# A change to a kernel

A Trainium2 kernel in raw Bass. Each change is traced through the code before it is run; then its result is given, and at the end why.

## The inputs

From the reference program:

~~~python
kernel_name = 'mk_decoder_postln_d4_seqx_r4_43de13'
~~~

The reference program's inputs, by name, type and shape:

~~~text
x: float32 [2, 1024, 256]
ctx_1024: float32 [2, 154, 256]
mask_1xSxS2_ff0: float32 [1, 1024, 154]
L0_attn_Wq: float32 [256, 256]
L0_attn_Wk: float32 [256, 256]
L0_attn_Wv: float32 [256, 256]
L0_attn_Wb: float32 [256, 4]
L0_attn_conv_q: float32 [256, 1, 4]
L0_attn_conv_k: float32 [256, 1, 4]
L0_attn_conv_v: float32 [256, 1, 4]
L0_attn_g: float32 [64]
L0_attn_Wo: float32 [256, 256]
L0_xattn_Wq: float32 [256, 256]
L0_xattn_bq: float32 [256]
L0_xattn_Wk: float32 [256, 16]
L0_xattn_bk: float32 [16]
L0_xattn_Wv: float32 [256, 16]
L0_xattn_bv: float32 [16]
L0_xattn_Wo: float32 [256, 256]
L0_xattn_bo: float32 [256]
L0_ffn_index_b: int32 [512]
L0_ffn_index_t: int32 [512]
L0_ffn_sw1: float32 [128, 256]
L0_ffn_sb1: float32 [128]
L0_ffn_sw2: float32 [128, 256]
L0_ffn_sb2: float32 [128]
L0_ffn_sw3: float32 [256, 128]
L0_ffn_sb3: float32 [256]
L0_ffn_s_ln_g: float32 [128]
L0_ffn_s_ln_b: float32 [128]
L0_ffn_sg_w: float32 [1, 256]
L0_ffn_sg_b: float32 [1]
L0_ffn_eg_w: float32 [8, 256]
L0_ffn_eg_b: float32 [8]
L0_ffn_exp_bias: float32 [8]
L0_ffn_ew1: float32 [8, 128, 256]
L0_ffn_eb1: float32 [8, 128]
L0_ffn_ew2: float32 [8, 128, 256]
L0_ffn_eb2: float32 [8, 128]
L0_ffn_ew3: float32 [8, 256, 128]
L0_ffn_eb3: float32 [8, 256]
L0_ffn_sel_ln_g: float32 [128]
L0_ffn_sel_ln_b: float32 [128]
L1_attn_W_dq: float32 [256, 64]
L1_attn_W_uq: float32 [64, 256]
L1_attn_q_ln_g: float32 [64]
L1_attn_q_ln_b: float32 [64]
L1_attn_W_dkv: float32 [256, 64]
L1_attn_W_ukv: float32 [64, 512]
L1_attn_kv_ln_g: float32 [64]
L1_attn_kv_ln_b: float32 [64]
L1_attn_W_o: float32 [256, 256]
L1_xattn_kernel_q: float32 [1, 1, 256, 256]
L1_xattn_kernel_k: float32 [1, 1, 256, 256]
L1_xattn_kernel_v: float32 [1, 1, 256, 256]
L1_xattn_bias_q: float32 [256]
L1_xattn_bias_k: float32 [256]
L1_xattn_bias_v: float32 [256]
L1_ffn_w_gate: float32 [1024, 256]
L1_ffn_w_up: float32 [1024, 256]
L1_ffn_w_down: float32 [256, 1024]
L2_attn_W_qkv: float32 [768, 256]
L2_attn_W_out: float32 [256, 256]
L2_xattn_Wq: float32 [256, 256]
L2_xattn_bq: float32 [256]
L2_xattn_Wk: float32 [256, 256]
L2_xattn_bk: float32 [256]
L2_xattn_Wv: float32 [256, 256]
L2_xattn_bv: float32 [256]
L2_xattn_Wo: float32 [256, 256]
L2_xattn_bo: float32 [256]
L2_ffn_wqkv: float32 [2, 256, 1536]
L2_ffn_q_scale: float32 [2, 64]
L2_ffn_k_scale: float32 [2, 64]
L2_ffn_wo: float32 [2, 512, 256]
L2_ffn_ln_g: float32 [2, 256]
L2_ffn_ln_b: float32 [2, 256]
L2_ffn_w1: float32 [2, 256, 1364]
L2_ffn_b1: float32 [2, 1364]
L2_ffn_w2: float32 [2, 682, 256]
L2_ffn_b2: float32 [2, 256]
L3_attn_W_in: float32 [256, 1024]
L3_attn_conv_w: float32 [512, 1, 4]
L3_attn_conv_b: float32 [512]
L3_attn_W_out: float32 [512, 256]
L3_xattn_Wq: float32 [256, 256]
L3_xattn_bq: float32 [256]
L3_xattn_Wkv: float32 [256, 512]
L3_xattn_bkv: float32 [512]
L3_xattn_Wo: float32 [256, 256]
L3_xattn_bo: float32 [256]
L3_ffn_Wg: float32 [8, 256]
L3_ffn_W1: float32 [8, 256, 1024]
L3_ffn_b1: float32 [8, 1024]
L3_ffn_W2: float32 [8, 1024, 256]
L3_ffn_b2: float32 [8, 256]
~~~

## The kernel

This version passes the check below. Parts that the changes do not touch are left out, as marked.

~~~python
from contextlib import ExitStack, contextmanager
import numpy as np
import concourse.bass as bass
from concourse import mybir
F32 = mybir.dt.float32
BF16 = mybir.dt.bfloat16
I32 = mybir.dt.int32
U32 = mybir.dt.uint32
ALU = mybir.AluOpType
ACT = mybir.ActivationFunctionType
AX = mybir.AxisListType.X
P = 128
B = 2
S = 1024
D = 256
DC = D // P
TOK = B * S
NT = TOK // P
# ... lines 19 to 51 left out
def setup(nc, K, w):
    K.late_count += 16 * 2
    with phase(nc, K.sems, "loaded ones_set masks_set") as (block, s):
        @block.sync
        def _(sp):
            sp.dma_start(K.XT[0][:], w["xT"]).then_inc(s["loaded"], 16)
            sp.dma_start(K.ctxT[:], w["ctxT"]).then_inc(K.late, 16)
            sp.dma_start(K.Xtok[:], w["xtok"]).then_inc(K.late, 16)
            sp.wait_ge(s["loaded"], 16 * (1 + len(K.ahead)))
        @block.scalar
        def _(act):
            for dst, src in K.ahead:
                act.dma_start(dst, src).then_inc(s["loaded"], 16)
        @block.gpsimd
        def _(pool):
# ... lines 67 to 69 left out
            def select(out, op, base, pattern, mult, fill=0.0, src=None):
                return pool.affine_select(out=out, in_=out if src is None else src, compare_op=op, fill=fill,
                                          base=base, pattern=pattern, channel_multiplier=mult)
# ... lines 73 to 89 left out
def finish(nc, K, wt, src, n_k, bias=None, relu=False, weights_at=None, w=None):
# ... lines 91 to 179 left out
        def _(pool):
            for t in range(NT) if bias is not None else ():
                pool.tensor_tensor(K.Xtok[:, t, :], K.Xtok[:, t, :], bias, ALU.add).then_inc(s["biased"], 1)
# ... lines 183 to 205 left out
    K.cur = 1 - K.cur
# ... lines 207 to 214 left out
        def _(sp):
            for dst, src in K.ahead:
                sp.dma_start(dst, src).then_inc(K.late, 16)
# ... lines 218 to 295 left out
    K.cur = 1 - K.cur
def project(nc, K, es, n_m, n_k, wt, src, evac_act, evac_dve, n_blk=NB, loads=(), late=(), width=lambda j: BLK, weights_at=None):
# ... lines 298 to 301 left out
        def _(sp):
            for dst, srcd in loads:
                sp.dma_start(dst, srcd).then_inc(s["loaded"], 16)
            if weights_at is not None:
                sp.wait_ge(K.late, weights_at)
            for dst, srcd in late:
                sp.dma_start(dst, srcd).then_inc(K.late, 16)
# ... lines 309 to 341 left out
        def _(sp):
            for dst, src in pairs[0::2]:
                sp.dma_start(dst, src).then_inc(s["loaded"], 16)
            for dst, src in later:
                sp.dma_start(dst, src).then_inc(K.late, 16)
            if pairs:
                sp.wait_ge(s["loaded"], 16 * len(pairs))
        @block.scalar
        def _(act):
            for dst, src in pairs[1::2]:
                act.dma_start(dst, src).then_inc(s["loaded"], 16)
# ... lines 353 to 355 left out
        def _(sp):
            sp.wait_ge(K.late, K.late_count)
# ... lines 358 to 406 left out
        Wq, Wk, Wv, _, bq, bk, bv, _ = early_single(K)
# ... lines 408 to 428 left out
def ctx_values(nc, K, V, Wv, bias_row, relu, live=True):
    with phase(nc, K.sems, "done summed") as (block, s):
        @block.tensor
        def _(pe):
            for n in range(2 * B):
                b, kt = divmod(n, 2)
                for k in range(DC):
                    last = pe.matmul(K.bank[n][:, 0:D], K.ctxT[:, k, b, kt * P:(kt + 1) * P], Wv[:, k, :], start=(k == 0), stop=(k == DC - 1))
                last.then_inc(s["done"], 1)
# ... lines 438 to 459 left out
        Wq, Wk, Wv, _, bq, bk, bv, _ = early_single(K)
# ... lines 461 to 475 left out
            def _(sp):
                issue_ffn_weights(sp, K, w)
# ... lines 478 to 486 left out
            def _(act):
                for n in range(2 * NB):
                    act.wait_ge(s["done"], n + 1)
                    j, kt = divmod(n, 2)
                    act.activation(ST[:, kt, j * BLK:(j + 1) * BLK], K.bank[n][:], ACT.Relu, scale=float(D) ** -0.5).then_inc(s["relued"], 1)
            @block.vector
            def _(dve):
                for n in range(2 * NB):
                    dve.wait_ge(s["relued"], n + 1)
                    j, kt = divmod(n, 2)
                    st = ST[:, kt, j * BLK:(j + 1) * BLK]
                    dve.tensor_tensor(st, st, maskT[:, kt, (j % 2) * BLK:(j % 2 + 1) * BLK], ALU.add)
# ... lines 499 to 511 left out
def inner(ap, n):
    return ap.unsqueeze(2).broadcast_to((ap.shape[0], ap.shape[1], n))
def cross_attention(nc, K, w, pre, scale, alibi=False):
# ... lines 515 to 726 left out
        K.experts_ahead = ()
# ... lines 728 to 765 left out
            def _(pool):
                pool.memset(PT[:, :, 1, :], 0.0).then_inc(s["zeroed"], 1)
# ... lines 768 to 851 left out
        def _(sp):
            for dst, src in K.ahead:
                sp.dma_start(dst, src).then_inc(K.late, 16)
# ... lines 855 to 868 left out
        def _(act):
            act.wait_ge(s["stats_done"], 1)
            act.activation(st[:, :, 8:9], st[:, :, 1:2], ACT.Sqrt, bias=K.eps[:, 0:1]).then_inc(s["std_done"], 1)
            for t in range(NT):
                act.wait_ge(s["turned"], t + 1)
                act.activation(xo[:, :, t * P:(t + 1) * P], K.bank[t % 4][:, 0:D].rearrange("p (c k) -> p c k", c=2), ACT.Copy).then_inc(s["std_done"], 1)
# ... lines 875 to 884 left out
    K.cur = 1 - K.cur
# ... lines 886 to 891 left out
def L3_attn(nc, K, w):
    with ExitStack() as es:
        Wout = sbuf(es, nc, "Wout", [P, L3A_M, D])
        Y = sbuf(es, nc, "Y", [P, L3A_M, TOK])
        with ExitStack() as inside:
# ... lines 897 to 903 left out
            with phase(nc, K.sems, "padded done gated h_done tap0_done tap1_done tap2_done conv_done silu_done") as (block, s):
                @block.sync
                def _(sp):
                    sp.dma_start(Wout[:], w["L3a_Wout"]).then_inc(K.late, 16)
# ... lines 908 to 921 left out
                def _(pool):
                    pool.memset(H[:, :, :, 0:TAPS - 1], 0.0).then_inc(s["padded"], 1)
                @block.scalar
                def _(act):
# ... lines 926 to 930 left out
                    def silu(n):
                        m, j = steps[n]
                        act.wait_ge(s["conv_done"], n + 1)
                        act.activation(Y[:, m, j * BLK:(j + 1) * BLK], acc[:, n % 6, :], ACT.Silu).then_inc(s["silu_done"], 1)
                    def tap0(n):
                        m, j = steps[n]
                        b, o = divmod(j * BLK, S)
                        act.wait_ge(s["h_done"], n + 1)
# ... lines 939 to 953 left out
                def _(dve):
                    def gate(n):
# ... lines 956 to 958 left out
                        dve.tensor_tensor(H[:, m, b, TAPS - 1 + o:TAPS - 1 + o + BLK], K.bank[2 * (n % 4)][:], sg[:, n % 4, :], ALU.mult).then_inc(s["h_done"], 1)
# ... lines 960 to 966 left out
                    for r in range(ROUNDS + 1):
# ... lines 968 to 970 left out
                        if r >= 1:
                            dve.wait_ge(s["h_done"], 2 * r)
# ... lines 973 to 976 left out
EXPERTS = 8
INTER = 1024
IC = INTER // P
EW = DC * INTER
SLOT_TILES = (2 * TOK + EXPERTS * (P - 1)) // P
ROUND = 1.5 * 2.0 ** 23
def L3_ffn_layout(i):
    W1, W2 = np.asarray(i["L3_ffn_W1"]), np.asarray(i["L3_ffn_W2"])
    b1 = np.asarray(i["L3_ffn_b1"]).reshape(EXPERTS * IC, P).T
    return {"L3f_Wg": rows(np.asarray(i["L3_ffn_Wg"]).T), "L3f_W1": np.stack([rows(a) for a in W1]), "L3f_W2": np.stack([rows(a) for a in W2]),
            "L3f_b1": np.ascontiguousarray(b1), "L3f_b2": np.asarray(i["L3_ffn_b2"])}
def number_experts(nc, K, es, dst, n):
    ints = sbuf(es, nc, "ints", [P, n], I32)
    with phase(nc, K.sems, "counted") as (block, s):
        @block.gpsimd
        def _(pool):
            pool.iota(ints[:], pattern=[[1, n]], base=0, channel_multiplier=0).then_inc(s["counted"], 1)
        @block.vector
        def _(dve):
            dve.wait_ge(s["counted"], 1)
            dve.tensor_copy(dst, ints[:])
class Room:
    def __init__(self, *areas):
        self.areas = [[a, 0, a.shape[1]] for a in areas]
    def take(self, form, n, dt=F32, **sizes):
# ... lines 1002 to 1010 left out
    K.expert_life = ExitStack()
    K.expert_W1 = sbuf(K.expert_life, nc, "W1", [P, EXPERTS * EW])
    K.expert_W2 = None
    K.experts_ahead = tuple(range(EARLY_EXPERTS))
def issue_expert(eng, K, w, part, e):
    if part == 0:
        eng.dma_start(K.expert_W1[:, e * EW:(e + 1) * EW].rearrange("p (k n) -> p k n", k=DC), w["L3f_W1"][e]).then_inc(K.weights_in, 16)
    else:
        eng.dma_start(K.expert_W2[:, e * EW:(e + 1) * EW].rearrange("p (m n) -> p m n", m=IC), w["L3f_W2"][e]).then_inc(K.weights_in, 16)
# ... lines 1020 to 1026 stand in the diff
        hold_experts(nc, K)
# ... lines 1028 to 1034 stand in the diff
        with ExitStack() as kept:
            W1 = K.expert_W1
            W2 = sbuf(kept, nc, "W2", [P, EXPERTS * IC * D])
            K.expert_W2 = W2
# ... lines 1039 to 1046 stand in the diff
            gathered = [s["gathered0"], s["gathered1"], s["gathered2"], s["gathered3"]]
            Y = sbuf(inside, nc, "y_of_token", [P, NT, 2, D])
            gT = sbuf(inside, nc, "gatesT", [EXPERTS, NT, P])
# ... lines 1050 to 1062 stand in the diff
                    ins = pe.transpose(K.bank[t // GT][0:EXPERTS, (t % GT) * P:(t % GT + 1) * P], gates_sum[:, t, :], K.ident[:])
                    if t % GT == GT - 1:
                        ins.then_inc(s["turned"], 1)
                for t in range(NT):
                    pe.wait_ge(s["turned_out"], t // GT + 1)
# ... lines 1068 to 1071 left out
            def _(dve):
# ... lines 1073 to 1076 left out
                def normalise(k):
# ... lines 1078 to 1081 left out
                    for t in groups[k]:
                        last = dve.tensor_scalar(K.Xtok[:, t, :], K.Xtok[:, t, :], st[:, t, 0:1], st[:, t, 8:9], ALU.subtract, ALU.mult)
                    last.then_inc(s["normed"], 1)
                add_bias(0)
# ... lines 1086 to 1092 stand in the diff
                                                     op0=ALU.mult, op1=ALU.add)
                        dve.drain()
                    for t in tiles:
                        dve.bn_stats(st[:, t, 2:8], K.Xtok[:, t, :])
                    dve.drain()
                    for t in tiles:
                        last = dve.bn_aggr(st[:, t, 0:2], st[:, t, 2:8])
                    last.then_inc(s["stats_done"], 1)
                    if k + 2 < len(groups):
                        add_bias(k + 2)
                    normalise(k)
# ... lines 1104 to 1109 stand in the diff
                    act.wait_ge(s["stats_done"], k + 1)
                    v = st[:, k * GT:(k + 1) * GT]
                    act.activation(v[:, :, 8:9], v[:, :, 1:2], ACT.Sqrt, bias=K.eps[:, 0:1]).then_inc(s["std_done"], 1)
            @block.sync
# ... lines 1114 to 1129 stand in the diff
        atf = left.take("p (t e) -> p t e", NT * 8, e=8)
        one = left.take("p (i t e) -> p i t e", 2 * NT * EXPERTS, i=2, e=EXPERTS)
        gates = left.take("p (i t e) -> p i t e", 2 * NT * EXPERTS, i=2, e=EXPERTS)
        chosen = left.take("p (t e) -> p t e", NT * EXPERTS, e=EXPERTS)
        upto = left.take("p (i t e) -> p i t e", 3 * NT * EXPERTS, i=3, e=EXPERTS)
        tiles = left.take("p (i e) -> p i e", 4 * EXPERTS, i=4)
        sl = left.take("p (a i t) -> p a i t", 3 * 2 * NT, a=3, i=2)
        passed = left.take("p (g e) -> p g e", SLOT_TILES * EXPERTS, e=EXPERTS)
        found = left.take("p (i g) -> p i g", 3 * SLOT_TILES, i=3)
# ... lines 1139 to 1142 left out
        with phase(nc, K.sems, names) as (block, s):
            @block.sync
            def _(sp):
                sp.dma_start(x_rows.rearrange("(t p) d -> p t d", p=P), K.Xtok[:]).then_inc(s["x_stored"], 16)
                for e in range(EARLY_EXPERTS if ready else 0, EXPERTS):
                    issue_expert(sp, K, w, 0, e)
                for e in range(EXPERTS):
                    issue_expert(sp, K, w, 1, e)
                sp.dma_start(b1[:], w["L3f_b1"]).then_inc(weights_in, 16)
                sp.wait_ge(s["x_stored"], 16)
# ... lines 1153 to 1160 stand in the diff
                for t in range(NT):
                    for k in range(DC):
                        ins = pe.matmul(K.bank[0][:, t * EXPERTS:(t + 1) * EXPERTS], xT[:, k, t * P:(t + 1) * P], Wg[:, k, :], start=(k == 0), stop=(k == DC - 1))
# ... lines 1164 to 1172 left out
                ins.then_inc(s["found"], 1)
            @block.scalar
            def _(act):
                act.wait_ge(s["ready"], 1)
                act.activation(ew[:, 1, :], ew[:, 0, :], ACT.Exp).then_inc(s["exp_done"], 1)
            @block.vector
            def _(dve):
# ... lines 1180 to 1186 stand in the diff
                step(dve.tensor_copy, L[:], K.bank[0][:, 0:NT * EXPERTS].rearrange("p (t e) -> p t e", e=EXPERTS))
                for t in range(NT):
                    dve.max(top[:, t, :], L[:, t, :])
# ... lines 1190 to 1192 left out
                dve.tensor_tensor(ew[:, 0, :], top[:, :, 1], top[:, :, 0], ALU.subtract).then_inc(s["ready"], 1)
# ... lines 1194 to 1229 left out
                step(dve.tensor_tensor, end, end, total, ALU.subtract)
                step(dve.tensor_tensor, end, end, middle(first, NT), ALU.add)
                step(dve.tensor_tensor, end, end, K.bank[5][:, 0:NT * EXPERTS].rearrange("p (t e) -> p t e", e=EXPERTS), ALU.add)
                for i in range(2):
                    dve.tensor_tensor(one[:, i], one[:, i], end, ALU.mult)
                dve.drain()
# ... lines 1236 to 1242 stand in the diff
                step(dve.tensor_scalar, hi, hi, ROUND, None, ALU.subtract)
                step(dve.scalar_tensor_tensor, lo, hi, -float(P), sl[:, 0], ALU.mult, ALU.add)
                flat = lambda v: v.rearrange("p i t -> p (i t)")
                dve.tensor_tensor(lo_hot, middle(num[:], PAIRS), inner(flat(lo), P), ALU.is_equal)
# ... lines 1247 to 1257 stand in the diff
                for i, width in enumerate((EW, IC)):
                    step(dve.tensor_scalar, found[:, i], found[:, 2], float(width), None, ALU.mult)
# ... lines 1260 to 1268 stand in the diff
        free = Room(early(K, 1280, EARLY - 1280), K.ctxT[:].rearrange("p c b n -> p (c b n)"))
        Xg = free.take("p (q d) -> p q d", 3 * D, q=3)
        XgT = free.take("p (q k t) -> p q k t", 3 * DC * P, q=3, k=DC)
        HT = K.XT[1].rearrange("p c t -> p (c t)")[:, 0:3 * INTER].rearrange("p (q m t) -> p q m t", q=3, m=IC)
# ... lines 1273 to 1299 stand in the diff
                    return pe.value_load(w_at[0:1, 0, bass.ds(i * 3 + q, 1)], min_val=0, max_val=(EXPERTS - 1) * EW)
                def turn_x(i, q):
                    pe.wait_ge(gathered[q], i * 16 + 16)
                    pe.wait_ge(s["x_out"], i * 3 + q + 1)
                    for k in range(DC):
                        ins = pe.transpose(K.bank[7][:, k * P:(k + 1) * P], Xg[:, q, k * P:(k + 1) * P], K.ident[:])
                    ins.then_inc(s["x_turned"], 1)
                def up(i, q):
                    pe.wait_ge(s["x_out"], i * 3 + q + 2)
                    pe.wait_ge(s["w_set"], i * 3 + q + 1)
                    for part in range(2):
                        pe.wait_ge(s["gelu_done"], i * 6 + 2 * q + part + 1)
# ... lines 1312 to 1315 left out
                        ins.then_inc(s["h_done"], 1)
                def down(i, q, at):
                    pe.wait_ge(s["y_out"], i * 3 + q + 3)
                    for c in range(IC):
                        if c % HALF == 0:
                            pe.wait_ge(s["gelu_done"], i * 6 + 2 * q + c // HALF + 7)
                        ins = pe.matmul(K.bank[6][:, 0:D], HT[:, q, c, :], W2[:, bass.ds(at + c * D, D)], start=(c == 0), stop=(c == IC - 1))
                    ins.then_inc(s["down_done"], 1)
# ... lines 1324 to 1333 left out
                pe.wait_ge(weights_in, 16 * (2 * EXPERTS + 1))
# ... lines 1335 to 1340 left out
            def _(dve):
                dve.sem_inc(s["x_out"], 1)
                dve.sem_inc(s["y_out"], 3)
                def x_out(i, q):
                    dve.wait_ge(s["x_turned"], i * 3 + q + 1)
                    dve.tensor_copy(XgT[:, q], K.bank[7][:, 0:D].rearrange("p (k t) -> p k t", k=DC)).then_inc(s["x_out"], 1)
                def weights(i, q):
                    at = dve.value_load(w_at[0:1, 1, bass.ds(i * 3 + q, 1)], min_val=0, max_val=(EXPERTS - 1) * IC)
                    dve.tensor_scalar(bt[:, q], b1[:, bass.ds(at, IC)], 0.0, None, ALU.add).then_inc(s["b_set"], 1)
                    at = dve.value_load(w_at[0:1, 0, bass.ds(i * 3 + q, 1)], min_val=0, max_val=(EXPERTS - 1) * EW)
                    dve.wait_ge(s["h_done"], i * 6 + 2 * q + 2)
                    dve.tensor_scalar(W1t, W1[:, bass.ds(at, EW)], 0.0, None, ALU.add).then_inc(s["w_set"], 1)
                def tile(i, q, ahead):
                    if ahead >= 2:
                        nq, ni = (q + 2) % 3, (i if q < 1 else i + 1)
# ... lines 1356 to 1362 stand in the diff
                weights(0, 0)
                x_out(0, 1)
                weights(0, 1)
                with dve.Fori(0, TURNS - 1) as i:
# ... lines 1367 to 1371 left out
            def _(act):
                act.sem_inc(s["gelu_done"], 6)
                act.sem_inc(s["down_done"], 3)
                act.sem_inc(s["h_done"], 2)
                with act.Fori(0, TURNS) as i:
                    for q in range(3):
                        act.wait_ge(s["down_done"], i * 3 + q + 1)
                        act.wait_ge(s["b_set"], i * 3 + q + 1)
                        for part in range(2):
                            act.wait_ge(s["h_done"], i * 6 + 2 * q + part + 3)
# ... lines 1382 to 1384 left out
                            ins.then_inc(s["gelu_done"], 1)
# ... lines 1386 to 1391 left out
    K.held = ExitStack()
    K.held_W = [sbuf(K.held, nc, f"W{n}", [P, INNER * D // P]) for n in "gud"]
# ... lines 1394 to 1396 left out
def L1_ffn(nc, K, w):
    xT = K.XT[K.cur]
# ... lines 1399 to 1404 left out
            def _(sp):
                issue_ffn_weights(sp, K, w)
    W = K.held_W
    with ExitStack() as es:
# ... lines 1409 to 1491 left out
                def _(pool):
                    pool.memset(minus_round[:], -ROUND).then_inc(s["constant"], 1)
                    pool.memset(plus_round[:], ROUND).then_inc(s["constant"], 1)
        Wg, Wu = (Wq[i][:].rearrange("p (c n) -> p c n", c=DC) for i in range(2))
# ... lines 1496 to 1499 left out
        with phase(nc, K.sems, names) as (block, s):
# ... lines 1501 to 1504 left out
            T = sbuf(es, nc, "h_scaled", [P, 2, INNER])
# ... lines 1506 to 1556 left out
                def step(t):
                    act.wait_ge(s["scale_done"], t + 1)
                    if t >= 2:
                        act.wait_ge(s["hq_done"], t - 1)
                    act.activation(T[:, t % 2, :], H[:, t % 2, :], ACT.Identity, bias=plus_round[:, 0:1], scale=inv[:, t % 4:t % 4 + 1]).then_inc(s["stepped"], 1)
# ... lines 1562 to 1591 left out
                    dve.tensor_tensor(H[:, t % 2, :], both(2), G[:, t % 2, :], ALU.mult).then_inc(s["h_done"], 1)
# ... lines 1593 to 1616 left out
    K.held = None
# ... lines 1618 to 1620 left out
def L2_attn(nc, K, w):
    xT = K.XT[K.cur]
# ... lines 1623 to 1642 left out
                def _(sp):
                    sp.dma_start(Wo[:], w["L2a_Wo"]).then_inc(K.late, 16)
# ... lines 1645 to 1739 left out
                def _(pool):
                    for n in range(steps):
                        t, c = divmod(n, DC)
                        if n >= 2:
                            pool.wait_ge(s["attn_done"], 2 * (n - 1))
                        pool.tensor_tensor(Qh[:, n % 2], middle(QT[:, c, t * P:(t + 1) * P], HALF), inner(in_half[:], P), ALU.mult).then_inc(s["q_spread"], 1)
# ... lines 1746 to 1773 left out
    with phase(nc, K.sems, "step") as (block, s):
# ... lines 1775 to 1846 left out
def feature_ln_rows(nc, K, J, n, halves_, src, dst, g, b, late=()):
# ... lines 1848 to 1853 left out
        def _(sp):
            for dst, src_ in late:
                sp.dma_start(dst, src_).then_inc(K.late, 16)
        @block.gpsimd
        def _(pool):
            pool.memset(std[:], 0.0).then_inc(s["prepared"], 1)
            pool.memset(wide[:], 0.0).then_inc(s["prepared"], 1)
            pool.wait_ge(s["prepared"], 2)
            pool.tensor_copy(wide[:, n - 1:n], J[:, 0:1]).then_inc(s["prepared"], 1)
# ... lines 1863 to 1933 left out
        def _(pool):
            for par in range(2):
                pool.memset(V[:, par].rearrange("p c t k -> p (c t k)"), 0.0).then_inc(s["zeroed"], 1)
        @block.tensor
        def _(pe):
            for t in range(NT):
                if t >= 8:
                    pe.wait_ge(s["act_out"] if t % 2 == 0 else s["dve_out"], (t - 8) // 2 + 1)
                pe.matmul(K.bank[t % 8][:, 0:D], cT[:, t * P:(t + 1) * P], ukv[:, D:2 * D], start=True, stop=True).then_inc(s["done"], 1)
        @block.scalar
        def _(act):
            act.wait_ge(s["zeroed"], 2)
            for t in range(0, NT, 2):
                act.wait_ge(s["done"], t + 1)
                act.activation(heads(V[:, 0, :, t, :], 0), heads(product(t), 0), ACT.Copy)
                act.activation(heads(V[:, 1, :, t, :], 1), heads(product(t), 1), ACT.Copy).then_inc(s["act_out"], 1)
        @block.vector
        def _(dve):
            dve.wait_ge(s["zeroed"], 2)
            for t in range(1, NT, 2):
                dve.wait_ge(s["done"], t + 1)
                dve.tensor_copy(heads(V[:, 0, :, t, :], 0), heads(product(t), 0))
                dve.tensor_copy(heads(V[:, 1, :, t, :], 1), heads(product(t), 1)).then_inc(s["dve_out"], 1)
def L1_attn(nc, K, w):
    xT = K.XT[K.cur]
# ... lines 1959 to 1982 left out
                with phase(nc, K.sems, "step") as (block, s):
                    @block.vector
                    def _(dve):
                        dve.tensor_scalar(masked[:], K.above[:], -1.0, None, ALU.mult)
                        dve.tensor_scalar(sign[:], K.head_rows[:], -scale, None, ALU.mult)
# ... lines 1988 to 2155 left out
PICKED = 512
# ... lines 2157 to 2170 left out
    with phase(nc, K.sems, "step") as (block, s):
        @block.sync
        def _(sp):
            for q in range(NT // TPB):
                sp.dma_start(K.rows[q * BLK:(q + 1) * BLK].rearrange("(t p) d -> p t d", p=P), K.Xtok[:, q * TPB:(q + 1) * TPB, :]).then_inc(K.rows_out, 16)
def finish_replaced(nc, K, src, wt, pool_of_rows, home):
# ... lines 2177 to 2179 left out
    with ExitStack() as es, phase(nc, K.sems, names) as (block, s):
# ... lines 2181 to 2187 left out
        def _(sp):
            for dst, src_ in K.ahead:
                sp.dma_start(dst, src_).then_inc(K.late, 16)
            for p in range(PAIRS):
                sp.wait_ge(s["tok_done"], 2 * p + 2)
                sp.dma_start(pool_of_rows[2 * p * P:(2 * p + 2) * P].rearrange("(t p) d -> p t d", p=P), K.Xtok[:, 2 * p:2 * p + 2, :]).then_inc(s[f"stored{p}"], 16)
        @block.gpsimd
        def _(pool):
            pool.wait_ge(K.rows_out, 16 * (NT // TPB + 1))
            for p in range(PAIRS):
                pool.wait_ge(s[f"stored{p}"], 16)
                for t in pair(p):
                    pool.indirect_dma_start(out=K.Xtok[:, t, :], out_offset=None, in_=pool_of_rows[:, :],
                                            in_offset=bass.IndirectOffsetOnAxis(ap=home[:, t:t + 1], axis=0)).then_inc(s[f"gathered{p}"], 16)
# ... lines 2202 to 2268 left out
    K.cur = 1 - K.cur
def L0_ffn(nc, K, w):
    xT = K.XT[K.cur]
# ... lines 2272 to 2274 left out
    K.rows = None
    shared_W1, shared_W2, b1, b2 = early_L0_ffn(K)
    with ExitStack() as es:
# ... lines 2278 to 2287 left out
        with ExitStack() as inn:
            W1, W2 = (sbuf(inn, nc, n, [P, DC, L0E * P]) for n in ("W1", "W2"))
            lng, lnb = (sbuf(inn, nc, n, [P, 2]) for n in ("lng", "lnb"))
            Wg = sbuf(inn, nc, "Wgate", [P, DC, L0E + 1])
# ... lines 2292 to 2304 left out
            with ExitStack() as ix, phase(nc, K.sems, "loaded counted index_done picked turned picked_out done silu_done z_done hit_done last_done found") as (block, s):
# ... lines 2306 to 2311 left out
                place = sbuf(ix, nc, "order", [P, PICKED])
# ... lines 2313 to 2316 left out
                sl = sbuf(ix, nc, "silu", [P, 2, BLK])
                slot = lambda p, part: K.bank[2 * (p % 4) + part][:]
# ... lines 2319 to 2328 left out
                def _(pool):
# ... lines 2330 to 2333 left out
                    for q in range(PT4):
                        pool.indirect_dma_start(out=Xm[:, q, :], out_offset=None, in_=pool_of_rows[0:TOK, :],
                                                in_offset=bass.IndirectOffsetOnAxis(ap=at[:, q:q + 1], axis=0)).then_inc(s["picked"], 16)
# ... lines 2337 to 2415 left out
                    dve.tensor_scalar(last[:, :, 1], last[:, :, 0], 0.0, None, ALU.is_gt).then_inc(s["found"], 1)
                    dve.scalar_tensor_tensor(out=last[:, :, 2], in0=last[:, :, 0], scalar=float(TOK - 1), in1=tok[:], op0=ALU.add, op1=ALU.subtract).then_inc(s["found"], 1)
                    dve.wait_ge(s["found"], 2)
                    dve.tensor_tensor(last[:, :, 2], last[:, :, 2], last[:, :, 1], ALU.mult).then_inc(s["found"], 1)
# ... lines 2420 to 2431 left out
                def _(pe):
                    for q in range(PT4):
                        for k in range(DC):
                            ins = pe.matmul(K.bank[0][:, q * 16:q * 16 + L0E + 1], XmT[:, k, q * P:(q + 1) * P], Wg[:, k, :], start=(k == 0), stop=(k == DC - 1))
                    ins.then_inc(s["scored"], 1)
# ... lines 2437 to 2459 left out
                    dve.tensor_scalar(d[:, 2, :], d[:, 1, :], -1.0, None, ALU.mult).then_inc(s["ready"], 1)
# ... lines 2461 to 2464 left out
                def _(act):
                    act.wait_ge(s["biased"], 1)
                    act.activation(sc[:], sc[:], ACT.Sigmoid).then_inc(s["sigma_done"], 1)
                    act.wait_ge(s["ready"], 1)
                    act.activation(d[:, 1:3, :], d[:, 1:3, :], ACT.Sigmoid).then_inc(s["weights_done"], 1)
# ... lines 2470 to 2490 left out
            def _(act):
                act.wait_ge(s["turned"], 1)
                act.activation(gT[:], K.bank[0][0:L0E + 1, :], ACT.Copy).then_inc(s["turned_out"], 1)
                act.wait_ge(s["stats_done"], 1)
                act.activation(st[:, :, 8:9], st[:, :, 1:2], ACT.Sqrt, bias=K.eps[:, 0:1]).then_inc(s["std_done"], 1)
# ... lines 2496 to 2523 left out
            def _(sp):
                sp.wait_ge(s["added"], PT4 * (L0E + 1) + 1)
                sp.dma_start(pool_of_rows[TOK:TOK + PICKED].rearrange("(q p) d -> p q d", p=P), acc[:]).then_inc(K.rows_out, 16)
# ... lines 2527 to 2535 left out
def L0_attn(nc, K, w):
    xT = K.XT[K.cur]
    with ExitStack() as es:
# ... lines 2539 to 2541 left out
        with ExitStack() as q_life:
# ... lines 2543 to 2547 left out
            with ExitStack() as inn:
# ... lines 2549 to 2554 left out
                with phase(nc, K.sems, names) as (block, s):
# ... lines 2556 to 2558 left out
                    def _(sp):
                        sp.dma_start(gc[:], w["L0a_g"][0:P].rearrange("(p o) -> p o", o=1)).then_inc(K.late, 16)
                        sp.dma_start(Wo[:], w["L0a_Wo"]).then_inc(K.late, 16)
                    @block.gpsimd
                    def _(pool):
# ... lines 2564 to 2566 left out
                        for lv in range(LEVELS + 1):
# ... lines 2568 to 2572 left out
                            for cmp_base, pat, mul in (
# ... lines 2574 to 2578 left out
                                pool.affine_select(out=v, in_=v, compare_op=ALU.is_ge, fill=0.0, base=cmp_base, pattern=pat,
                                                   channel_multiplier=mul).then_inc(s["masked"], 1)
# ... lines 2581 to 2609 left out
                    def _(act):
                        def take(m):
# ... lines 2612 to 2655 left out
            with ExitStack() as inn:
                GT = NT // 2
# ... lines 2658 to 2668 left out
                GRP = 4
                groups = [range(a, a + GRP) for a in range(0, NT, GRP)]
                names = "beta_out squared summed root recip k_normed k_ready k_turned k_out masks_cut a_done0 a_done1 cut0 cut1 m_ready0 m_ready1 x_done0 x_done1 x_out0 x_out1 y_done0 y_done1 doubled"
                with phase(nc, K.sems, names) as (block, s):
                    a_done, m_ready, x_done = (s["a_done0"], s["a_done1"]), (s["m_ready0"], s["m_ready1"]), (s["x_done0"], s["x_done1"])
                    x_out, y_done, cut = (s["x_out0"], s["x_out1"]), (s["y_done0"], s["y_done1"]), (s["cut0"], s["cut1"])
# ... lines 2675 to 2823 left out
                    pool.tensor_copy(wide[:, NCH - 2:NCH], pick[:]).then_inc(s["step"], 1)
# ... lines 2825 to 2848 left out
                def _(act):
                    for t in range(NT):
                        act.wait_ge(s["wu_done"], t + 1)
                        act.activation(KV[:, t, :], K.bank[t % 2][:], ACT.Copy).then_inc(s["wu_out"], 1)
# ... lines 2853 to 2879 left out
                def _(sp):
                    for i, half in rows_of:
                        sp.dma_start(of_rows(qk_c, i, half, slice(0, NT)), first_rows(QK, i, half, slice(0, NT))).then_inc(K.late, 16)
                @block.scalar
                def _(act):
                    for i, half in rows_of:
                        act.dma_start(of_rows(wu_c, i, half, slice(0, NT)), first_rows(KV, i, half, slice(0, NT))).then_inc(K.late, 16)
# ... lines 2887 to 2908 left out
                def _(pe):
                    pe.wait_ge(s["scanned"], 1)
                    for c in range(DC):
                        ins = pe.transpose(K.bank[0][0:NCH, c * P:(c + 1) * P], dC[:, c, :], K.ident[:])
                    ins.then_inc(s["turned"], 1)
            arrive(nc, K)
            with ExitStack() as inn, phase(nc, K.sems, "d_done rows_d_done dot_done dot_cut wd_done u_done qd_done rows_done rows_in0 rows_in1 o_done squared summed root recip scaled turned out") as (block, s):
# ... lines 2916 to 2921 left out
                GRP = 4
                groups = [range(a, a + GRP) for a in range(0, NT, GRP)]
# ... lines 2924 to 3014 left out
LH, LHD = 8, 64
LM = LH * LHD // P
HIDP = 6 * P
# ... lines 3018 to 3027 left out
    base = (half + f(0.4 * LHD)) / f(1.4 * LHD)
# ... lines 3029 to 3051 left out
        def _(act):
            act.activation(sh[:, 0, 1:], v[:, 0], ACT.Copy)
        @block.vector
        def _(dve):
            dve.tensor_copy(sh[:, 1, 1:], v[:, 1])
# ... lines 3057 to 3286 left out
def add_residual(nc, K, n_k, wt, src, bias, old, new, late=(), weights_at=None):
# ... lines 3288 to 3291 left out
        def _(sp):
            if weights_at is not None:
                sp.wait_ge(K.late, weights_at)
            for dst, src_ in late:
                sp.dma_start(dst, src_).then_inc(K.late, 16)
# ... lines 3297 to 3335 left out
                        def _(sp):
                            sp.wait_ge(K.late, tables_at)
                            sp.dma_start(Wo[:], w[pre + "Wo"]).then_inc(K.late, 16)
                            for i in range(L2D if l == 0 else 0):
                                sp.dma_start(ln_of[:, i, 0], w[f"L2f{i}_g"]).then_inc(K.late, 16)
                                sp.dma_start(ln_of[:, i, 1], w[f"L2f{i}_b"]).then_inc(K.late, 16)
                        @block.tensor
                        def _(pe):
                            pe.wait_ge(K.late, tables_at)
                        @block.gpsimd
                        def _(pool):
                            if l == 0:
                                pool.memset(J[:], 0.5 / P)
                                pool.memset(sh[:, :, 0:1], 0.0)
                        @block.scalar
                        def _(act):
                            act.activation(sh[:, :, 1:], X[:, 1, :].rearrange("p (b t) -> p b t", b=B), ACT.Copy)
# ... lines 3353 to 3406 left out
                        def _(dve):
                            dve.wait_ge(K.late, weights_at)
                            for n, (m, j) in enumerate(steps):
                                dve.wait_ge(s["gelu_done"], n + 1)
                                dve.scalar_tensor_tensor(out=GT[:, m, j * BLK:(j + 1) * BLK], in0=K.bank[2 * (n % 4)][:], scalar=b1[:, m:m + 1],
                                                         in1=ge[:, n % 2, :], op0=ALU.add, op1=ALU.mult).then_inc(s["out"], 1)
# ... lines 3413 to 3415 left out
                    with phase(nc, K.sems, "step") as (block, s):
                        @block.vector
                        def _(dve):
                            dve.tensor_tensor(x1[:, 0, :], x1[:, 0, :], x0[:, 0, :], ALU.add)
                        @block.gpsimd
                        def _(pool):
                            pool.tensor_tensor(x1[:, 1, :], x1[:, 1, :], x0[:, 1, :], ALU.add)
# ... lines 3423 to 3425 left out
        K = Fixed()
        K.sems, K.cur = [], 0
        K.out, K.stored = out, nc.alloc_semaphore("stored")
        K.late, K.late_count = nc.alloc_semaphore("late_weights"), 0
        K.held = None
        K.expert_life, K.experts_ahead = None, ()
        K.weights_in = nc.alloc_semaphore("L3f_weights_in")
        K.rows, K.rows_out = None, nc.alloc_semaphore("rows_in_dram")
        row_pool = nc.dram_tensor("L0f_rows", [TOK + PICKED, D], F32, kind="Internal").ap()
        K.XT = [sbuf(es, nc, f"XT{i}", [P, DC, TOK])[:] for i in range(2)]
        K.Xtok = sbuf(es, nc, "Xtok", [P, NT, D])
        K.ctxT = sbuf(es, nc, "ctxT", [P, DC, B, 256])
        K.ones = sbuf(es, nc, "ones", [P, 8 * P])
        K.ident = sbuf(es, nc, "ident", [P, P])
        K.identb = sbuf(es, nc, "identb", [P, P], BF16)
        K.causal_T = sbuf(es, nc, "causal_T", [P, P])
        K.head_cols = sbuf(es, nc, "head_cols", [P, 8, P])
        K.head_rows = sbuf(es, nc, "head_rows", [P, 8])
        K.above = sbuf(es, nc, "above", [P, P], BF16)
        K.below = sbuf(es, nc, "below", [P, P], BF16)
        K.live_keys = sbuf(es, nc, "live_keys", [P, 1])
        K.eps = sbuf(es, nc, "eps", [P, 1])
        K.psum = es.enter_context(nc.psum_tensor("psum", [P, 8, BLK], F32))
        K.bank = [K.psum[:, i, :] for i in range(8)]
# ... lines 3450 to 3479 left out
                def _(sp):
                    sp.dma_start(out.rearrange("b (t p) d -> p (b t) d", p=P), K.Xtok[:]).then_inc(K.stored, 16)
                    sp.wait_ge(K.stored, 16)
# ... lines 3483 to 3506 left out
~~~

## The check

Each version is built for the chip and then run in the instruction-level simulator with its race detector on. The run must end, and the outputs must be finite and agree with the reference within bounds. A version can fail by a data race, a semaphore race, a deadlock, NaN or inf, wrong values, a read of memory that it has not written, or a refusal by the build. The simulator fills memory that was never written with NaN and refuses most reads of bytes that still belong to an earlier tile.

## Change 1, to the kernel above

~~~diff
--- before.py
+++ after.py
@@ -1020,7 +1020,7 @@
 def L3_ffn(nc, K, w):
     xT = K.XT[K.cur]
     x_rows = nc.dram_tensor("L3f_x_rows", [TOK, D], F32, kind="Internal").ap()
-    y_rows = nc.dram_tensor("L3f_y_rows", [SLOT_TILES * P, D], F32, kind="Internal").ap()
+    y_rows = nc.dram_tensor("L3f_y_rows", [(2 * NT + 1) * P, D], F32, kind="Internal").ap()
     weights_in = K.weights_in
     ready = K.expert_life is not None
     if not ready:
@@ -1028,7 +1028,7 @@
         K.experts_ahead = ()
     with ExitStack() as es:
         left = Room(early(K, 1040, EARLY - 1040), K.ctxT[:].rearrange("p c b n -> p (c b n)"))
-        slot = left.take("p (i t) -> p i t", 2 * NT, U32, i=2)
+        row_at = left.take("p g -> p g", SLOT_TILES, U32)
         ew = left.take("p (i t) -> p i t", 4 * NT, i=4)
         gates_sum = left.take("p (t e) -> p t e", NT * EXPERTS, e=EXPERTS)
         Wg, b2 = early_gate(K), early_b2(K)
@@ -1039,8 +1039,8 @@
             b1 = sbuf(kept, nc, "b1", [P, EXPERTS * IC])
             token_at = sbuf(kept, nc, "token_at_slot", [P, SLOT_TILES], U32)
             w_at = sbuf(kept, nc, "weights_at", [P, 2, SLOT_TILES], I32)
-            route_tokens(nc, K, w, xT, x_rows, W1, W2, b1, weights_in, slot, ew, token_at, w_at, Wg, gates_sum, left, ready)
-            run_experts(nc, K, x_rows, y_rows, W1, W2, b1, weights_in, token_at, w_at)
+            route_tokens(nc, K, w, xT, x_rows, W1, W2, b1, weights_in, row_at, ew, token_at, w_at, Wg, gates_sum, left, ready)
+            run_experts(nc, K, x_rows, y_rows, W1, W2, b1, weights_in, token_at, row_at, w_at)
         GT = 4
         names = "gathered0 gathered1 gathered2 gathered3 stats_done std_done normed turned turned_out bias_done bias_out"
         with ExitStack() as inside, phase(nc, K.sems, names) as (block, s):
@@ -1050,13 +1050,7 @@
             bias_bank = lambda t: K.bank[4 + (t // 2) % 4][:, (t % 2) * D:(t % 2 + 1) * D]
             st = sbuf(inside, nc, "ln_stats", [P, NT, 9])
             groups = [range(k, k + GT) for k in range(0, NT, GT)]
-            @block.gpsimd
-            def _(pool):
-                for k, tiles in enumerate(groups):
-                    for t in tiles:
-                        for i in range(2):
-                            pool.indirect_dma_start(out=Y[:, t, i, :], out_offset=None, in_=y_rows[:, :],
-                                                    in_offset=bass.IndirectOffsetOnAxis(ap=slot[:, i, t:t + 1], axis=0)).then_inc(gathered[k], 16)
+            chosen_rows = lambda i, k: y_rows[(i * NT + k * GT + 1) * P:(i * NT + (k + 1) * GT + 1) * P].rearrange("(t p) d -> p t d", p=P)
             @block.tensor
             def _(pe):
                 for t in range(NT):
@@ -1086,7 +1080,7 @@
                 add_bias(1)
                 for k, tiles in enumerate(groups):
                     dve.wait_ge(s["bias_out"], (k + 1) * GT)
-                    dve.wait_ge(gathered[k], 16 * 2 * GT)
+                    dve.wait_ge(gathered[k], 16 * 2)
                     for i in range(2):
                         for t in tiles:
                             dve.scalar_tensor_tensor(out=K.Xtok[:, t, :], in0=Y[:, t, i, :], scalar=ew[:, 2 + i, t:t + 1], in1=K.Xtok[:, t, :],
@@ -1104,6 +1098,8 @@
             @block.scalar
             def _(act):
                 for k in range(len(groups)):
+                    act.dma_start(Y[:, k * GT:(k + 1) * GT, 1, :], chosen_rows(1, k)).then_inc(gathered[k], 16)
+                for k in range(len(groups)):
                     act.wait_ge(s["turned"], k + 1)
                     act.activation(gT[:, k * GT:(k + 1) * GT, :].rearrange("e t k -> e (t k)"), K.bank[k][0:EXPERTS, :], ACT.Copy).then_inc(s["turned_out"], 1)
                 for k in range(len(groups)):
@@ -1114,16 +1110,18 @@
             def _(sp):
                 rows_of = K.out.rearrange("b (t p) d -> p (b t) d", p=P)
                 for k in range(len(groups)):
+                    sp.dma_start(Y[:, k * GT:(k + 1) * GT, 0, :], chosen_rows(0, k)).then_inc(gathered[k], 16)
+                for k in range(len(groups)):
                     sp.wait_ge(s["normed"], k + 1)
                     sp.dma_start(rows_of[:, k * GT:(k + 1) * GT, :], K.Xtok[:, k * GT:(k + 1) * GT, :]).then_inc(K.stored, 16)
                 sp.wait_ge(K.stored, 16 * len(groups))
-def route_tokens(nc, K, w, xT, x_rows, W1, W2, b1, weights_in, slot, ew, token_at, w_at, Wg, gates_sum, left, ready):
+def route_tokens(nc, K, w, xT, x_rows, W1, W2, b1, weights_in, row_at, ew, token_at, w_at, Wg, gates_sum, left, ready):
     PAIRS = 2 * NT
     with ExitStack() as es:
         ints = left.take("p n -> p n", P, I32)
-        token_ints = left.take("p (i t) -> p i t", 2 * NT, I32, i=2)
+        token_ints = left.take("p (i t) -> p i t", 3 * NT, I32, i=3)
         num = left.take("p n -> p n", P)
-        place = left.take("p (i t) -> p i t", 2 * NT, i=2)
+        place = left.take("p (i t) -> p i t", 3 * NT, i=3)
         L = left.take("p (t e) -> p t e", NT * EXPERTS, e=EXPERTS)
         top = left.take("p (t e) -> p t e", NT * 8, e=8)
         at = left.take("p (t e) -> p t e", NT * 8, U32, e=8)
@@ -1153,8 +1151,9 @@
             @block.gpsimd
             def _(pool):
                 pool.iota(ints[:], pattern=[[1, P]], base=0, channel_multiplier=0).then_inc(s["counted"], 1)
-                pool.iota(token_ints[:, 0], pattern=[[1, NT]], base=0, channel_multiplier=0).then_inc(s["counted"], 1)
-                pool.iota(token_ints[:, 1], pattern=[[0, NT]], base=0, channel_multiplier=1).then_inc(s["counted"], 1)
+                for i in range(2):
+                    pool.iota(token_ints[:, i], pattern=[[1, NT]], base=i * NT + 1, channel_multiplier=0).then_inc(s["counted"], 1)
+                pool.iota(token_ints[:, 2], pattern=[[0, NT]], base=0, channel_multiplier=1).then_inc(s["counted"], 1)
             @block.tensor
             def _(pe):
                 pe.wait_ge(K.late, K.late_count)
@@ -1180,7 +1179,7 @@
                 def step(f, *args):
                     f(*args)
                     dve.drain()
-                dve.wait_ge(s["counted"], 3)
+                dve.wait_ge(s["counted"], 4)
                 dve.tensor_copy(num, ints)
                 dve.tensor_copy(place[:], token_ints[:])
                 dve.wait_ge(s["scored"], 1)
@@ -1236,7 +1235,6 @@
                 for i in range(2):
                     dve.reduce_sum(sl[:, 0, i], one[:, i], AX)
                 dve.drain()
-                dve.tensor_copy(slot[:], sl[:, 0])
                 hi, lo = sl[:, 1], sl[:, 2]
                 step(dve.tensor_scalar, hi, sl[:, 0], -(P / 2 - 0.5), 1.0 / P, ALU.add, ALU.mult)
                 step(dve.tensor_scalar, hi, hi, ROUND, None, ALU.add)
@@ -1247,11 +1245,11 @@
                 step(dve.tensor_tensor, hi_hot[:, :, 0], middle(num[:, 0:SLOT_TILES], PAIRS), inner(flat(hi), SLOT_TILES), ALU.is_equal)
                 for i in range(2):
                     v = hi_hot[:, i * NT:(i + 1) * NT]
-                    dve.tensor_tensor(v[:, :, 1], v[:, :, 0], inner(place[:, 1], SLOT_TILES), ALU.mult)
+                    dve.tensor_tensor(v[:, :, 1], v[:, :, 0], inner(place[:, 2], SLOT_TILES), ALU.mult)
                 dve.drain()
                 for i in range(2):
                     v = hi_hot[:, i * NT:(i + 1) * NT]
-                    ins = dve.tensor_tensor(v[:, :, 0], v[:, :, 0], inner(place[:, 0], SLOT_TILES), ALU.mult)
+                    ins = dve.tensor_tensor(v[:, :, 0], v[:, :, 0], inner(place[:, i], SLOT_TILES), ALU.mult)
                 ins.then_inc(s["hot_done"], 1)
                 step(dve.tensor_tensor, passed[:], middle(past, SLOT_TILES), inner(num[:, 0:SLOT_TILES], EXPERTS), ALU.is_le)
                 step(dve.reduce_sum, found[:, 2], passed[:, :, 0:EXPERTS - 1], AX)
@@ -1260,9 +1258,12 @@
                 step(dve.tensor_copy, w_at[:], found[:, 0:2])
                 dve.wait_ge(s["found"], 1)
                 step(dve.tensor_copy, found[:, 0:2], K.bank[7][:, 0:2 * SLOT_TILES].rearrange("p (a g) -> p a g", a=2))
-                step(dve.scalar_tensor_tensor, found[:, 0], found[:, 0], float(P), found[:, 1], ALU.mult, ALU.add)
-                dve.tensor_copy(token_at[:], found[:, 0])
-def run_experts(nc, K, x_rows, y_rows, W1, W2, b1, weights_in, token_at, w_at):
+                dve.scalar_tensor_tensor(row_at[:], found[:, 0], float(P), found[:, 1], ALU.mult, ALU.add)
+                step(dve.tensor_scalar, found[:, 2], found[:, 0], NT + 0.5, float(NT), ALU.is_gt, ALU.mult)
+                step(dve.tensor_tensor, found[:, 0], found[:, 0], found[:, 2], ALU.subtract)
+                step(dve.tensor_scalar, found[:, 0], found[:, 0], 1.0, 0.0, ALU.subtract, ALU.max)
+                dve.scalar_tensor_tensor(token_at[:], found[:, 0], float(P), found[:, 1], ALU.mult, ALU.add)
+def run_experts(nc, K, x_rows, y_rows, W1, W2, b1, weights_in, token_at, row_at, w_at):
     HALF = IC // 2
     TURNS = SLOT_TILES // 3
     with ExitStack() as es:
@@ -1273,27 +1274,35 @@
         W1t = K.XT[0].rearrange("p c t -> p (c t)")[:, 0:EW]
         Yt = free.take("p (q d) -> p q d", 3 * D, q=3)
         bt = free.take("p (q m) -> p q m", 3 * IC, q=3)
-        names = "gathered0 gathered1 gathered2 stored0 stored1 stored2 x_turned x_out w_set b_set h_done gelu_done down_done y_out"
+        names = "gathered0 gathered1 gathered2 stored0 stored1 stored2 x_turned x_out w_set b_set h_done gelu_done down_done y_out y_free"
         with phase(nc, K.sems, names) as (block, s):
             gathered = [s["gathered0"], s["gathered1"], s["gathered2"]]
             stored = [s["stored0"], s["stored1"], s["stored2"]]
             @block.gpsimd
             def _(pool):
-                for g in range(SLOT_TILES):
+                def gather(g):
                     if g >= 3:
                         pool.wait_ge(s["x_turned"], g - 2)
                     pool.indirect_dma_start(out=Xg[:, g % 3, :], out_offset=None, in_=x_rows[:, :],
                                             in_offset=bass.IndirectOffsetOnAxis(ap=token_at[:, g:g + 1], axis=0)).then_inc(gathered[g % 3], 16)
+                def scatter(g):
+                    pool.wait_ge(s["y_out"], g + 4)
+                    pool.indirect_dma_start(out=y_rows[:, :], out_offset=bass.IndirectOffsetOnAxis(ap=row_at[:, g:g + 1], axis=0),
+                                            in_=Yt[:, g % 3, :], in_offset=None).then_inc(stored[g % 3], 16)
+                pool.sem_inc(s["y_free"], 3)
+                for g in range(3):
+                    gather(g)
+                for g in range(SLOT_TILES):
+                    if g + 3 < SLOT_TILES:
+                        gather(g + 3)
+                    scatter(g)
+                    if g >= 1:
+                        pool.wait_ge(stored[(g - 1) % 3], 16 * ((g - 1) // 3 + 1))
+                        pool.sem_inc(s["y_free"], 1)
             @block.sync
             def _(sp):
                 for q in range(3):
-                    sp.sem_inc(stored[q], 16)
-                with sp.Fori(0, TURNS) as i:
-                    for q in range(3):
-                        sp.wait_ge(s["y_out"], i * 3 + q + 4)
-                        sp.dma_start(y_rows[bass.ds(i * (3 * P) + q * P, P), :], Yt[:, q, :]).then_inc(stored[q], 16)
-                for q in range(3):
-                    sp.wait_ge(stored[q], 16 * (TURNS + 1))
+                    sp.wait_ge(stored[q], 16 * TURNS)
             @block.tensor
             def _(pe):
                 def expert(i, q):
@@ -1356,7 +1365,7 @@
                         x_out(ni, nq)
                         weights(ni, nq)
                     dve.wait_ge(s["down_done"], i * 3 + q + 4)
-                    dve.wait_ge(stored[q], i * 16 + 16)
+                    dve.wait_ge(s["y_free"], i * 3 + q + 1)
                     dve.tensor_copy(Yt[:, q], K.bank[6][:, 0:D]).then_inc(s["y_out"], 1)
                 x_out(0, 0)
                 dve.wait_ge(weights_in, 16 * (2 * EXPERTS + 1))
~~~

### Trace

1. The diff, hunk by hunk.
 - y_rows shrinks from SLOT_TILES*P rows to (2*NT+1)*P rows.
 - `slot` (32 words, U32) is replaced by `row_at` (SLOT_TILES words, U32) in `left`, and is passed to both helpers.
 - The last phase loses its 32 indirect gathers on pool. Eight plain loads into Y replace them: four on act (i=1) and four on sync (i=0), each adding 16 to gathered[k]. The dve wait becomes 32.
 - token_ints and place grow to three planes. There are four iotas, and the `counted` wait becomes 4.
 - The `slot` copy goes. The hot matrices use place[:, 2] and place[:, i]. row_at is derived, then token_at.
 - run_experts moves its stores from sync to pool as indirect scatters to y_rows, with a new semaphore y_free. The dve wait on stored[q] becomes a wait on y_free. Sync only waits for 16*TURNS.

2. Sizes. SLOT_TILES = (4096 + 1016)//128 = 39, so TURNS = 13 and 13*3 = 39 with no remainder. y_rows has 33*128 = 4224 rows.

3. Does row_at survive run_experts? `left` starts at word 1040 of the early area, while `free` in run_experts starts at 1280. The first three takes are 39 + 64 + 128 = 231 words, ending at 1271 if takes are laid out in order (lines 1002 to 1010 are left out). Before, they ended at 1264. 1271 is below 1280, so Xg, XgT, Yt and bt do not land on row_at, ew or gates_sum. The whole of `left` grows by 7 + 16 + 16 = 39 words. EARLY is not shown, so its total cannot be formed.

4. Iotas. Plane 0 holds 1..16, plane 1 holds 17..32 (base 1*16+1), and plane 2 holds the partition. The increments are 1 + 2 + 1 = 4, and `dve.wait_ge(s["counted"], 4)` needs all of them. `dve.tensor_copy(place[:], token_ints[:])` has matching shapes. Values stay at or below 127.

5. Hot matrices. v[:, :, 1] is built from v[:, :, 0] times place[:, 2]. After a drain, v[:, :, 0] is multiplied by place[:, i]. For a filled slot, found[:, 0] is i*16 + t + 1 and found[:, 1] is p. For an empty slot the one-hot sum is 0 in both.

6. The dve tail. row_at = found0*128 + found1, at most 32*128 + 127 = 4223, inside 4224 rows. The undrained neighbour writes found[:, 2] and reads found[:, 0], so it does not touch what row_at writes or overwrite what it reads. found[:, 2] was last needed for w_at, which is copied earlier in a step. Found0 = 16 gives 0 under `is_gt` 16.5, then tile 15. Found0 = 17 gives 16, then 1, then tile 0. Found0 = 32 gives tile 15. An empty slot gives 0, then -1, then max 0, so token 0. Every read follows a drained write. token_at is right, and row_at of an empty slot is row 0.

7. Are all rows read later written? chosen_rows(i, k) starts at (i*16 + 4k + 1)*128. For i=0, k=0 that is rows 128..639; for i=1, k=3 it is 3712..4223. Each pair (token, i) owns one slot, so rows 128..4223 are each written once. Row 0 is never read. In the last phase gathered[k] receives 16 from act and 16 from sync. The dve wait for 32 needs both in full, so a partial count cannot pass. The act loads are issued ahead of its waits, so they depend on nothing there.

8. y_free. Pool adds 3, then 1 after each retired scatter. Tile g on dve waits for g+1. For g=0, 1, 2 the initial 3 is enough. For g=3 one retirement is needed, that of scatter 0, which used the same Yt third. For g=38 the value 39 needs 36 retirements, scatters 0..35, and 35 is the earlier user of slot 2. The reuse of Yt is ordered.

9. Can pool block? Iteration g runs gather(g+3), waiting x_turned >= g+1, then scatter(g), waiting y_out >= g+4, which is 3 plus g+1 evacuations. dve tile g needs x_out(g+2), whose gather is issued in iteration g-1 before scatter(g-1). That in turn needs iteration g-2 finished, meaning y_out of g-2 and scatter g-3 landed, both earlier than dve tile g. A middle trip, g=10: gather 12 is issued in iteration 9, after y_out of tile 8. Last trips: for g >= 36 no gather is issued. The PE order is left out, but turn_x(g+3) cannot precede x_out(g+2), which bounds it. No cycle appears.

10. The stored semaphores. stored[q] takes 13 scatters, 208 = 16*13. The wait in iteration g is for scatter g-1. The next scatter on that semaphore is g+2, not yet issued, so two increments do not mix. Sync's final wait for 208 covers all of them, including scatter 38, which pool never waits for.

11. Are two scatters ordered where they write the same bytes? In iteration g, `scatter(g)` is issued and only afterwards comes `pool.wait_ge(stored[(g - 1) % 3], ...)`. Scatter g-1 may therefore be in flight when scatter g starts. The wait before scatter g is on y_out, reached from y_free, which only proves scatter g-3. Iteration g-1 retired g-2. So g-1 and g are unordered.

12. Do they share bytes? Every empty slot has row_at 0. The full tiles come to 32, and rounding for eight experts adds at most 7 tiles (4096 is a multiple of 128, so the eight remainders cannot all be nonzero with less than one extra full tile between them). Typical counts use about 36 of 39 tiles. The trailing tiles are then wholly empty, each sending 128 rows to row 0. Scatters 37 and 38 would both write y_rows[0]. An expert's partly filled last tile can also sit beside another such tile. The old stores wrote disjoint ranges, so this overlap is new.

13. Does the shared pool queue order them? The Trainium skill, "DMA: Bandwidth & Descriptors", says two DMAs through the same engine and queue are not ordered in their writes, and only the completion semaphore orders them. It also says repeated destination indices in one scatter must be unique and that one writer's data lands. Row 0 is discarded, so the values do not suffer, but the two writes remain unordered. If accesses are tracked by `out=y_rows[:, :]`, every neighbouring pair overlaps, not only the trailing ones.

14. Weighing. Arithmetic, bounds, the Yt handover and the final loads hold, so values would come out right. The open fault is scatter g against scatter g-1 on y_rows, with row 0 as the real common address and no semaphore between them. This is a write-after-write data race in DRAM, met at the first pair of overlapping scatters. The remaining doubt is whether the detector takes one pool queue as ordered. The forecast is a data race.

Verdict before the run: it fails with a data race (chance of passing: 42 in 100).

### Result

The version failed with a data race.

~~~text
RaceCondition: Single-core race (core 0)
WRITE(L3f_y_rows) without proper synchronization with prior op WRITE(L3f_y_rows) that updates stored2_32616 to 176, but this WRITE only waited on stored2_32616 >= 160 since its last clear or decrement (33 increments before that are not counted). Both are SDMA packets (numbered per (queue, engine) ring, over the whole run, in the order their producers registered them): prior is packets on SWDGE queue 0 (qPoolDynamic) engines 0,1,2,3,4,5,6,7,8,9,10,11,12,13,14,15 (#88 on engine 0); current is packets on SWDGE queue 0 (qPoolDynamic) engines 0,1,2,3,4,5,6,7,8,9,10,11,12,13,14,15 (#90 on engine 0): [cut]
Prior Instruction I-32964 :  PL DMACopy out=[dt.float32@L3f_y_rows_set:[[256, 4224], [1, 256]]] in=[dt.float32@early_weights_63_set+3328:[[3840, 128], [1, 256]], dt.uint32@early_weights_63_set+1072:[[3840, 128], [1, 1]], R[Pool_last_index_32962]] queue=qPoolDynamic mode=Copy oob_is_err=True cce_op=AluOpType.bypass single_packet=False ant_dge_precooked=False  update:S[stored2_32616]+=16
Current Instruction I-32974 :  PL DMACopy out=[dt.float32@L3f_y_rows_set:[[256, 4224], [1, 256]]] in=[dt.float32@early_weights_63_set+2816:[[3840, 128], [1, 256]], dt.uint32@early_weights_63_set+1073:[[3840, 128], [1, 1]], R[Pool_last_index_32972]] queue=qPoolDynamic mode=Copy oob_is_err=True cce_op=AluOpType.bypass single_packet=False ant_dge_precooked=False  update:S[stored0_32614]+=16
~~~

## Trying a fix

Steps 11 and 12 found it. The prior write, raising `stored2` to 176, is scatter 32; the current one, on `stored0`, is scatter 33, and the 160 waited for is scatter 29. Scatter g must wait for scatter g-1, so the existing wait belongs ahead of `scatter(g)`.

~~~diff
--- before.py
+++ after.py
@@ -1296,8 +1296,8 @@
                     if g + 3 < SLOT_TILES:
                         gather(g + 3)
-                    scatter(g)
                     if g >= 1:
                         pool.wait_ge(stored[(g - 1) % 3], 16 * ((g - 1) // 3 + 1))
                         pool.sem_inc(s["y_free"], 1)
+                    scatter(g)
             @block.sync
             def _(sp):
~~~

Each scatter now starts after the full count of its predecessor, so all writes to row 0 by different scatters are ordered. The wait names a scatter already issued, so it cannot block; `y_free` keeps its counts and is raised no later in program order. Scatter 38 is still covered by sync's wait for 208. The remaining risk is a fault hidden behind this one, such as repeated row 0 indices inside one scatter or the new loads of the last phase. Chance of passing: 88 in 100.

The patched version passed the check.

The pass confirms that one wait per neighbouring pair cures the fault for the check, with no deadlock or count fault behind it; it was not run on a chip. It does not show the result of row 0 repeated inside one scatter, which the patch leaves and nothing reads. The patch gives up the overlap of neighbouring scatters, also where their rows are disjoint. The rest of the change stays, and no other printed place needs the repair.

## Why change 1 failed

The deciding rule is on the Trainium skill's DMA page: a shared queue does not order the writes of two DMAs, and only the full completion count does. Before the change the sync stores wrote disjoint row ranges, so their writes needed no order among themselves. By the code a chip's results would not suffer: row 0 is never read, and rows 128 to 4223 each have one writer (not run).

On a chip. Only the checker objects to this; by the code and the pages no harm to the result on a chip follows (not run).

The trace in hindsight. Steps 11 to 13 decided it, and they hold on the missing wait, the shared row 0 and the pool queue that gives these writes no order.

The result settles step 14's doubt: the detector does not take one pool queue as ordering the writes of these two scatters. It also speaks against step 13's conditional reading by `out=y_rows[:, :]`, since the first pair of scatters was not the one reported. Step 12's "about 36 of 39 tiles" was a guess, and its examples 37 and 38 are not the pair reported, though the mechanism is likely the same.

Step 3 rested on the left-out allocator; the index offset in the message agrees with `row_at` starting at word 1040. Step 9 rested partly on left-out PE lines; the patched version's pass supports the absence of a cycle in the simulator.

To carry over. When plain stores to disjoint rows become indirect scatters that can share a row, a dummy row included, check that any two of them that may write the same row are ordered, for example by a wait, direct or through a chain, for the earlier one's full completion count; sharing a queue does not order their writes.
